# A change to a kernel

A Trainium2 kernel in Tile. Each change is traced through the code before it is run; then its result is given, and at the end why.

## The inputs

The reference program's inputs, by name, type and shape:

~~~text
x: float32 [128, 64, 768]
adj: float32 [128, 64, 64]
L0_gnn_W_left: float32 [768, 768]
L0_gnn_b_left: float32 [768]
L0_gnn_W_self: float32 [768, 768]
L0_gnn_b_self: float32 [768]
L0_gnn_W_right: float32 [768, 768]
L0_gnn_b_right: float32 [768]
L0_gnn_gamma: float32 [768]
L0_gnn_beta: float32 [768]
L1_gnn_Wq: float32 [768, 768]
L1_gnn_bq: float32 [768]
L1_gnn_Wk: float32 [768, 768]
L1_gnn_bk: float32 [768]
L1_gnn_Wv: float32 [768, 768]
L1_gnn_bv: float32 [768]
L1_gnn_beta: float32 []
~~~

## The kernel

This version passes the check below.

~~~python
import math
from collections import deque
from contextlib import ExitStack
from functools import partial
import concourse.bass as bass
import concourse.tile as tile
from concourse import mybir
from concourse.masks import make_identity
from concourse._compat import with_exitstack
F32 = mybir.dt.float32
AF = mybir.ActivationFunctionType
ALU = mybir.AluOpType
AX = mybir.AxisListType
PSUM = bass.MemoryType.PSUM
P = 128
B, L, D = 128, 64, 768
H, HD = 12, 64
KC = D // P
HC = KC // 2
HALF = D // 2
T = 4
NTOK = T * P
HTOK = NTOK // 2
NBLK = B * L // NTOK
HP = H // 2
NHG = HC
MASKED = -9000000000000000.0
ORDER = (1, 2, 6, 5, 7, 4, 3)
@with_exitstack
def gnn_two_layers(ctx: ExitStack, tc, x, adj, wl, bl, ws, bs, wr, br, gamma, beta,
                   wq, bq, wk, bk, wv, bv, abeta, out):
    nc = tc.nc
    const = ctx.enter_context(tc.tile_pool(name="const", bufs=1))
    x1_p = ctx.enter_context(tc.tile_pool(name="x1_p", bufs=3 * T))
    tp = ctx.enter_context(tc.tile_pool(name="tp", bufs=2))
    l0 = ctx.enter_context(tc.tile_pool(name="l0", bufs=1))
    l0t = ctx.enter_context(tc.tile_pool(name="l0t", bufs=T))
    tmp = ctx.enter_context(tc.tile_pool(name="tmp", bufs=2))
    wst = ctx.enter_context(tc.tile_pool(name="wst", bufs=4))
    st = ctx.enter_context(tc.tile_pool(name="st", bufs=2))
    ps_st = ctx.enter_context(tc.tile_pool(name="ps_st", bufs=2, space=PSUM))
    ps_tr = ctx.enter_context(tc.tile_pool(name="ps_tr", bufs=2, space=PSUM))
    ps_mm = ctx.enter_context(tc.tile_pool(name="ps_mm", bufs=2, space=PSUM))
    x_t = x.rearrange("b l d -> (b l) d").rearrange("(n t p) d -> n t p d", t=T, p=P)
    adj_t = adj.rearrange("b l m -> (b l) m").rearrange("(n t p) m -> n p t m", t=T, p=P)
    out_t = out.rearrange("b l d -> (b l) d").rearrange("(n t p) d -> n t p d", t=T, p=P)
    def row(v, name):
        t = const.tile([P, D], F32, tag=name, name=name)
        nc.scalar.dma_start(out=t, in_=v.partition_broadcast(P))
        return t
    def column(v, name):
        t = const.tile([P, KC], F32, tag=name, name=name)
        nc.scalar.dma_start(out=t, in_=v.rearrange("(c p) -> p c", p=P))
        return t
    bias = {"s": row(bs, "bs"), "l": row(bl, "bl"), "r": row(br, "br")}
    gamma_b = row(gamma, "gamma")
    beta_b = row(beta, "beta")
    bias["v"] = row(bv, "bv")
    bias["q"], bias["k"] = column(bq, "bq"), column(bk, "bk")
    abeta_c = const.tile([P, 1], F32, tag="abeta", name="abeta")
    nc.scalar.dma_start(out=abeta_c, in_=abeta.partition_broadcast(P))
    ident = const.tile([P, P], F32, tag="ident", name="ident")
    make_identity(nc, ident)
    ident_g = const.tile([P, L], F32, tag="ident_g", name="ident_g")
    nc.vector.tensor_add(ident_g, ident[:, 0:L], ident[:, L:P])
    side = const.tile([P, 2, L], F32, tag="side", name="side")
    nc.gpsimd.memset(side, 1.0)
    for half in range(2):
        for g in range(2):
            sign = 1 if half == g else -1
            nc.gpsimd.affine_select(
                out=side[half * L : (half + 1) * L, g, :], in_=side[half * L : (half + 1) * L, g, :],
                compare_op=ALU.is_gt, fill=0.0, base=0, pattern=[[-sign, L]], channel_multiplier=sign,
            )
    def quarters(w):
        return w[:, 0:HC, 0:HALF], w[:, 0:HC, HALF:D], w[:, HC:KC, 0:HALF], w[:, HC:KC, HALF:D]
    pieces = {}
    qk_d = tc.dram_tile([NHG, 7, P, 2, HC, P], F32, name="qk_d")
    with tc.tile_pool(name="prep", bufs=1) as prep:
        for nm, w in (("s", ws), ("l", wl), ("r", wr), ("v", wv), ("q", wq), ("k", wk)):
            w_pce = w.rearrange("(c p) e -> p c e", p=P)
            wt = prep.tile([P, KC, D], F32, tag="w", name=f"w_{nm}")
            nc.sync.dma_start(out=wt, in_=w_pce)
            b11, b12, b21, b22 = quarters(wt)
            tt = [prep.tile([P, HC, HALF], F32, tag=f"t{i}", name=f"t{i}_{nm}") for i in range(4)]
            nc.vector.tensor_tensor(tt[0], b12, b11, ALU.subtract)
            nc.vector.tensor_tensor(tt[1], b22, tt[0], ALU.subtract)
            nc.vector.tensor_tensor(tt[2], b22, b12, ALU.subtract)
            nc.vector.tensor_tensor(tt[3], b21, tt[1], ALU.subtract)
            if nm in "slrv":
                d = tc.dram_tile([4, P, HC, HALF], F32, name=f"d_{nm}")
                for i in range(4):
                    nc.sync.dma_start(out=d[i], in_=tt[i])
                q11, _, q21, q22 = quarters(w_pce)
                pieces[nm] = {1: q11, 2: q21, 3: q22, 5: d[0], 6: d[1], 7: d[2], 4: d[3]}
            else:
                sbuf = {1: b11, 2: b21, 3: b22, 5: tt[0], 6: tt[1], 7: tt[2], 4: tt[3]}
                for i, t in sbuf.items():
                    for hg in range(NHG):
                        nc.sync.dma_start(out=qk_d[hg, i - 1, :, "qk".index(nm)], in_=t[:, :, hg * P : (hg + 1) * P])
    l1 = ctx.enter_context(tc.tile_pool(name="l1", bufs=1))
    l1s = ctx.enter_context(tc.tile_pool(name="l1s", bufs=2))
    blocks = {}
    steps = deque()
    def later(key, *fs):
        steps.extend((key, f) for f in fs)
    def step():
        if steps:
            steps.popleft()[1]()
    def settle(key):
        while any(k == key for k, _ in steps):
            step()
    def transposed(src, xT, t):
        for c0 in range(0, KC, 3):
            ps = ps_tr.tile([P, 4, P], F32, tag="tr", name="ps_x")
            for c in range(3):
                nc.tensor.transpose(ps[:, c, :], src[:, (c0 + c) * P : (c0 + c + 1) * P], ident)
            nc.scalar.copy(xT[:, c0 : c0 + 3, t * P : (t + 1) * P], ps[:, 0:3, :])
    def combined(xT):
        a11, a12 = xT[:, 0:HC, 0:HTOK], xT[:, HC:KC, 0:HTOK]
        a21, a22 = xT[:, 0:HC, HTOK:NTOK], xT[:, HC:KC, HTOK:NTOK]
        s1, s2, s4 = (tp.tile([P, HC, HTOK], F32, tag=f"S{i}", name=f"S{i}") for i in (1, 2, 4))
        nc.gpsimd.tensor_tensor(s1, a21, a22, ALU.add)
        nc.gpsimd.tensor_tensor(a21, a11, a21, ALU.subtract)
        nc.gpsimd.tensor_tensor(s2, s1, a11, ALU.subtract)
        nc.gpsimd.tensor_tensor(s4, a12, s2, ALU.subtract)
        return {1: a11, 2: a12, 3: s4, 4: a22, 5: s1, 6: s2, 7: a21}
    def moments(key, tiles, eps):
        mv = st.tile([P, T, 2], F32, tag="mv", name="mv")
        std = st.tile([P, T], F32, tag="std", name="std")
        rstd = st.tile([P, T], F32, tag="rstd", name="rstd")
        def one(t):
            stats = st.tile([P, 2, 6], F32, tag="stats", name="stats")
            for h in range(2):
                nc.vector.bn_stats(stats[:, h, :], tiles[t][:, h * HALF : (h + 1) * HALF])
            nc.vector.bn_aggr(mv[:, t, :], stats.rearrange("p h s -> p (h s)"))
        def root():
            nc.vector.tensor_scalar_add(std, mv[:, :, 1], eps)
            nc.scalar.activation(std, std, AF.Sqrt)
        later(key, *[partial(one, t) for t in range(T)], root)
        later(key, lambda: nc.vector.reciprocal(rstd, std))
        return [(mv[:, t, 0:1], rstd[:, t : t + 1]) for t in range(T)]
    def seven(width, factors, first, last):
        X, Y, u = {}, {}, {}
        for i in ORDER:
            for j in range(2):
                if i == 1:
                    X[j] = ps_st.tile([P, 512], F32, tag="X", name="ps_X")
                if i in (2, 5):
                    Y[j] = ps_st.tile([P, 512], F32, tag="Y", name="ps_Y")
                ps = (X if i in (1, 6, 7, 4) else Y)[j][:, 0:width]
                fs = factors(i, j)
                for k, (a, b) in enumerate(fs):
                    nc.tensor.matmul(ps, lhsT=a, rhs=b, start=(k == 0 and i in (1, 2, 5)), stop=(k == len(fs) - 1),
                                     skip_group_check=True)
                if i == 1:
                    u[j, 1] = first(j, 0, ps)
                elif i == 2:
                    last(j, 0, 0, ps, u[j, 1])
                elif i == 6:
                    u[j, 2] = first(j, 1, ps)
                elif i == 7:
                    u[j, 3] = first(j, 1, ps)
                    last(j, 1, 1, Y[j][:, 0:width], u[j, 3])
                elif i == 4:
                    last(j, 1, 0, ps, None)
                elif i == 3:
                    last(j, 0, 1, ps, u[j, 2])
                step()
    def by_tokens(nm, S, last):
        wt = {}
        def factors(i, j):
            if j == 0:
                wt[i] = wst.tile([P, HC, HALF], F32, tag="w", name=f"w{nm}")
                nc.sync.dma_start(out=wt[i], in_=pieces[nm][i])
            return [(S[i][:, k, j * P : (j + 1) * P], wt[i][:, k, :]) for k in range(HC)]
        def first(j, b, ps):
            u = tmp.tile([P, HALF], F32, tag=f"u{b}", name="u", bufs=4 if b else 2)
            nc.vector.tensor_tensor(u, ps, bias[nm][:, b * HALF : (b + 1) * HALF], ALU.add)
            return u
        seven(HALF, factors, first, lambda j, m, n, ps, part: last(2 * m + j, n, ps, part))
    def loads(n):
        blk = blocks[n] = {}
        blk["x"] = [x1_p.tile([P, D], F32, tag="x1", name=f"x1_{n}_{t}") for t in range(T)]
        for t in range(T):
            nc.sync.dma_start(out=blk["x"][t], in_=x_t[n, t])
        blk["at"] = tmp.tile([P, T, L], F32, tag="adj", name=f"adj_{n}", bufs=3)
        nc.sync.dma_start(out=blk["at"], in_=adj_t[n])
    def attention0(n):
        blk = blocks[n]
        at = blk["at"]
        xT = tp.tile([P, KC, NTOK], F32, tag="xT", name=f"hT_{n}")
        for t in range(T):
            transposed(blk["x"][t], xT, t)
        u = ps_mm.tile([P, T, L], F32, tag="mm", name=f"u_{n}")
        for t in range(T):
            for c in range(KC):
                for g in range(2):
                    tok = slice(t * P + g * L, t * P + (g + 1) * L)
                    nc.tensor.matmul(u[g * L : (g + 1) * L, t, :], lhsT=xT[:, c, tok], rhs=xT[:, c, tok],
                                     start=(c == 0), stop=(c == KC - 1))
        blk["S"] = combined(xT)
        def bc(v):
            return v[:, :, None].to_broadcast([P, T, L])
        a = l0.tile([P, T, L], F32, tag="a", name=f"a_{n}")
        a2 = l0.tile([P, T, 2, L], F32, tag="a2", name=f"a2_{n}")
        dg = st.tile([P, T], F32, tag="dg", name=f"dg_{n}")
        blk["a2"], blk["dg"] = a2, dg
        z = st.tile([P, T], F32, tag="z0", name="z0")
        def shifted():
            mx = st.tile([P, T], F32, tag="mx0", name="mx0")
            nc.vector.tensor_reduce(mx, u, AX.X, ALU.max)
            nc.vector.tensor_tensor(a, u, bc(mx), ALU.subtract)
            nc.scalar.activation(a, a, AF.Exp, scale=1.0 / math.sqrt(D))
        def masked():
            nc.vector.tensor_reduce(z, a, AX.X, ALU.add)
            nc.vector.tensor_tensor(a, a, at, ALU.mult)
        def normed():
            d = st.tile([P, T], F32, tag="d0", name="d0")
            nc.vector.tensor_reduce(d, a, AX.X, ALU.add)
            nc.vector.scalar_tensor_tensor(d, z, 1e-10, d, ALU.mult, ALU.add)
            rd = st.tile([P, T], F32, tag="rd0", name="rd0")
            nc.vector.reciprocal(rd, d)
            for c in range(2):
                nc.vector.tensor_tensor(a2[:, :, c, :], a, bc(rd), ALU.mult)
        def diagonal():
            nc.vector.tensor_tensor(a, a2[:, :, 0, :], ident_g[:, None, :].to_broadcast([P, T, L]), ALU.mult)
            nc.vector.tensor_reduce(dg, a, AX.X, ALU.add)
        shifted()
        later(("a", n), masked, normed, diagonal)
    def sides(n):
        blk = blocks[n]
        settle(("a", n))
        aps = ps_tr.tile([P, T, P], F32, tag="tr", name="ps_a")
        for t in range(T):
            nc.tensor.transpose(aps[:, t, :], blk["a2"][:, t].rearrange("p c m -> p (c m)"), ident)
        aT = l0.tile([P, T, P], F32, tag="aT", name=f"aT_{n}")
        nc.vector.tensor_tensor(aT, aps, side.rearrange("p g l -> p (g l)")[:, None, :].to_broadcast([P, T, P]),
                                ALU.mult)
        blk["aT"] = aT
    def self_part(n):
        blk = blocks[n]
        o = [l0t.tile([P, D], F32, tag="o", name=f"o_{n}_{t}") for t in range(T)]
        def last(t, h, ps, part):
            cols = slice(h * HALF, (h + 1) * HALF)
            nc.vector.tensor_tensor(o[t][:, cols], ps, bias["s"][:, cols] if part is None else part, ALU.add)
        by_tokens("s", blk["S"], last)
        blk["o"] = o
    def side_part(n, nm):
        blk = blocks[n]
        if nm == "l":
            blk["lr"] = [l0t.tile([P, 2, D], F32, tag="lr", name=f"lr_{n}_{t}") for t in range(T)]
        lr = blk["lr"]
        def last(t, h, ps, part):
            cols = slice(h * HALF, (h + 1) * HALF)
            for g in range(2):
                rows = slice(g * L, (g + 1) * L)
                half = g if nm == "l" else 1 - g
                nc.vector.tensor_tensor(lr[t][half * L : (half + 1) * L, g, cols], ps[rows],
                                        bias[nm][rows, cols] if part is None else part[rows], ALU.add)
        by_tokens(nm, blk["S"], last)
    def context0(n):
        blk = blocks[n]
        xt, o, dg = blk["x"], blk["o"], blk["dg"]
        for t in range(T):
            for h in range(2):
                cols = slice(h * HALF, (h + 1) * HALF)
                ps = ps_mm.tile([P, 512], F32, tag="mm", name="ps_ctx")
                for g in range(2):
                    nc.tensor.matmul(ps[g * L : (g + 1) * L, 0:HALF], lhsT=blk["aT"][:, t, g * L : (g + 1) * L],
                                     rhs=blk["lr"][t][:, g, cols], start=True, stop=True)
                nc.vector.scalar_tensor_tensor(o[t][:, cols], o[t][:, cols], dg[:, t : t + 1], ps[:, 0:HALF],
                                               ALU.mult, ALU.add)
        key = ("o", n)
        def affine(t, mean, rstd):
            nc.vector.scalar_tensor_tensor(o[t], o[t], mean, gamma_b, ALU.subtract, ALU.mult)
        def affine2(t, mean, rstd):
            nc.vector.scalar_tensor_tensor(o[t], o[t], rstd, beta_b, ALU.mult, ALU.add)
        def residual(t):
            nc.vector.scalar_tensor_tensor(o[t], o[t], 0.0, xt[t], ALU.max, ALU.add)
        def norm(t, mean, rstd):
            nc.vector.tensor_scalar(xt[t], o[t], mean, rstd, ALU.subtract, ALU.mult)
        for t, mr in enumerate(moments(key, o, 1e-12)):
            later(key, partial(affine, t, *mr), partial(affine2, t, *mr), partial(residual, t))
        for t, mr in enumerate(moments(key, o, 1e-5)):
            later(key, partial(norm, t, *mr))
    def transposed1(n):
        blk = blocks[n]
        settle(("o", n))
        xT = tp.tile([P, KC, NTOK], F32, tag="xT", name=f"xT_{n}")
        for t in range(T):
            transposed(blk["x"][t], xT, t)
        blk["S"] = combined(xT)
        at = blk["at"]
        m8 = l0.tile([P, T, L], F32, tag="m8", name=f"m8_{n}")
        nc.vector.tensor_scalar(m8, at, 0.0, 1.0 / math.sqrt(HD), ALU.is_gt, ALU.mult)
        add = l0.tile([P, T, L], F32, tag="add", name=f"add_{n}")
        off = l0.tile([P, T, L], F32, tag="a", name="off")
        nc.vector.tensor_scalar(off, at, 0.0, MASKED, ALU.is_le, ALU.mult)
        nc.vector.tensor_scalar(add, at, 0.0, abeta_c, ALU.max, ALU.mult)
        nc.vector.tensor_add(add, add, off)
        blk["m8"], blk["add"] = m8, add
    def values(n):
        blk = blocks[n]
        v = l1.tile([P, T, 2, HP, HD], F32, tag="v", name=f"v_{n}")
        blk["v"] = v
        def last(t, h, ps, part):
            def pairs(a):
                return a.rearrange("p (j r d) -> p r j d", r=2, d=HD)
            add = pairs(bias["v"][:, h * HALF : (h + 1) * HALF] if part is None else part)
            for r in range(2):
                for g in range(2):
                    rows = slice(g * L, (g + 1) * L)
                    nc.vector.tensor_tensor(v[r * L : (r + 1) * L, t, g, h * 3 : (h + 1) * 3, :],
                                            pairs(ps)[rows, r], add[rows, r], ALU.add)
        by_tokens("v", blk["S"], last)
    def scores(n, hg):
        blk = blocks[n]
        S = blk["S"]
        qk = [l1.tile([P, 2, NTOK], F32, tag=nm, name=nm) for nm in "qk"]
        wt = {}
        def factors(i, j):
            if j == 0:
                wt[i] = wst.tile([P, 2, HC, P], F32, tag="w", name="wqk")
                nc.sync.dma_start(out=wt[i], in_=qk_d[hg, i - 1])
            return [(wt[i][:, j, k, :], S[i][:, k, :]) for k in range(HC)]
        def first(j, b, ps):
            u = tmp.tile([P, HTOK], F32, tag=f"u{b}", name="uqk", bufs=4 if b else 2)
            c = b * HC + hg
            nc.scalar.activation(u, ps, AF.Identity, bias=bias["qk"[j]][:, c : c + 1])
            return u
        def last(j, m, h, ps, part):
            dst = qk[j][:, h, m * HTOK : (m + 1) * HTOK]
            if part is None:
                nc.scalar.activation(dst, ps, AF.Identity, bias=bias["qk"[j]][:, h * HC + hg : h * HC + hg + 1])
            else:
                nc.vector.tensor_tensor(dst, ps, part, ALU.add)
        seven(HTOK, factors, first, last)
        q, k = qk
        s = l1s.tile([P, T, 2, 2, L], F32, tag="s", name="s")
        sc = [ps_mm.tile([P, T, 2, L], F32, tag="mm", name=f"sc{r}") for r in range(2)]
        for t in range(T):
            for c in range(2):
                for r in range(2):
                    rows = slice(r * HD, (r + 1) * HD)
                    for g in range(2):
                        tok = slice(t * P + g * L, t * P + (g + 1) * L)
                        nc.tensor.matmul(sc[r][g * L : (g + 1) * L, t, c, :], lhsT=q[rows, c, tok],
                                         rhs=k[rows, c, tok], start=True, stop=True)
        m8, add = blk["m8"], blk["add"]
        for r in range(2):
            nc.vector.tensor_tensor(s[:, :, :, r, :], sc[r], m8[:, :, None, :].to_broadcast([P, T, 2, L]), ALU.mult)
        s4 = s.rearrange("p t c r m -> p t (c r) m")
        s8 = s.rearrange("p t c r m -> p (t c r) m")
        mx = st.tile([P, T * 4], F32, tag="mx1", name="mx1")
        z = st.tile([P, T * 4], F32, tag="z1", name="z1")
        rz = st.tile([P, T * 4], F32, tag="rz1", name="rz1")
        def per_row(v):
            return v[:, :, None].to_broadcast([P, T * 4, L])
        def exponentials():
            nc.vector.tensor_tensor(s8, s8, per_row(mx), ALU.subtract)
            nc.scalar.activation(s8, s8, AF.Exp)
        def sums():
            nc.vector.tensor_reduce(z, s8, AX.X, ALU.add)
            nc.vector.reciprocal(rz, z)
        later(("s", n, hg),
              lambda: nc.vector.tensor_tensor(s4, s4, add[:, :, None, :].to_broadcast([P, T, 4, L]), ALU.add),
              lambda: nc.vector.tensor_reduce(mx, s8, AX.X, ALU.max),
              exponentials, lambda: None, sums,
              lambda: nc.vector.tensor_tensor(s8, s8, per_row(rz), ALU.mult))
        blk[hg] = s
    def attend(n, hg):
        blk = blocks[n]
        xt, v = blk["x"], blk["v"]
        settle(("s", n, hg))
        e = blk.pop(hg)
        eT = l1.tile([P, T, 2, P], F32, tag="eT", name="eT")
        for t0 in range(0, T, 2):
            ps = ps_tr.tile([P, 4, P], F32, tag="tr", name="ps_e")
            for t in range(2):
                for c in range(2):
                    nc.tensor.transpose(ps[:, 2 * t + c, :], e[:, t0 + t, c].rearrange("p r m -> p (r m)"), ident)
            nc.scalar.copy(eT[:, t0 : t0 + 2].rearrange("p t c i -> p (t c) i"), ps)
        y = [ps_mm.tile([P, T, 2, HD], F32, tag="mm", name=f"ps_y{r}") for r in range(2)]
        for t in range(T):
            for c in range(2):
                for r in range(2):
                    rows = slice(r * L, (r + 1) * L)
                    for g in range(2):
                        cols = slice(g * L, (g + 1) * L)
                        nc.tensor.matmul(y[r][cols, t, c, :], lhsT=eT[rows, t, c, cols],
                                         rhs=v[rows, t, g, hg + c * HC, :], start=True, stop=True)
        for t in range(T):
            res = xt[t].rearrange("p (c k r d) -> p r c k d", c=2, k=HC, r=2)
            for r in range(2):
                nc.vector.tensor_add(res[:, r, :, hg, :], res[:, r, :, hg, :], y[r][:, t])
    def finish(n):
        xt = blocks[n]["x"]
        def norm(t, mean, rstd):
            nc.vector.tensor_scalar(xt[t], xt[t], mean, rstd, ALU.subtract, ALU.mult)
            nc.sync.dma_start(out=out_t[n, t], in_=xt[t])
        for t, mr in enumerate(moments(("f", n), xt, 1e-5)):
            later(("f", n), partial(norm, t, *mr))
        del blocks[n]
    def layer0(n, before_left=lambda: None):
        self_part(n)
        before_left()
        side_part(n, "l")
        sides(n)
        if n > 0 and n + 1 < NBLK:
            loads(n + 1)
        side_part(n, "r")
        context0(n)
    loads(0)
    loads(1)
    attention0(0)
    layer0(0)
    attention0(1)
    for n in range(NBLK):
        if n > 0:
            attend(n - 1, 2)
            finish(n - 1)
        if n + 1 < NBLK:
            layer0(n + 1, lambda: transposed1(n))
        else:
            transposed1(n)
        values(n)
        scores(n, 0)
        if n + 2 < NBLK:
            attention0(n + 2)
        scores(n, 1)
        attend(n, 0)
        scores(n, 2)
        attend(n, 1)
    attend(NBLK - 1, 2)
    finish(NBLK - 1)
    settle(("f", NBLK - 1))
_INS = ["x", "adj", "L0_gnn_W_left", "L0_gnn_b_left", "L0_gnn_W_self", "L0_gnn_b_self", "L0_gnn_W_right",
        "L0_gnn_b_right", "L0_gnn_gamma", "L0_gnn_beta", "L1_gnn_Wq", "L1_gnn_bq", "L1_gnn_Wk", "L1_gnn_bk",
        "L1_gnn_Wv", "L1_gnn_bv", "L1_gnn_beta"]
_TRANSPOSED = ("L0_gnn_W_left", "L0_gnn_W_self", "L0_gnn_W_right")
def kernel(**inputs):
    import numpy as _np
    import concourse.bacc as _bacc
    import concourse.tile as _tile
    from concourse import mybir as _mybir
    from concourse.bass_utils import run_bass_kernel_spmd as _run
    nc = _bacc.Bacc("TRN2", target_bir_lowering=False, num_devices=1)
    arrays, args = {}, []
    for name in _INS:
        a = _np.asarray(inputs[name])
        if name in _TRANSPOSED:
            a = a.T
        a = _np.ascontiguousarray(a).reshape(a.shape or (1,))
        arrays[f"in_{name}_dram"] = a
        args.append(nc.dram_tensor(f"in_{name}_dram", a.shape, _mybir.dt.from_np(a.dtype), kind="ExternalInput").ap())
    out = nc.dram_tensor("out_0_dram", (B, L, D), F32, kind="ExternalOutput").ap()
    with _tile.TileContext(nc) as tc:
        gnn_two_layers(tc, *args, out)
    r = _run(nc, [arrays], core_ids=[0])
    return r.results[0]["out_0_dram"]
~~~

## The check

Each version is built for the chip and then run in the instruction-level simulator with its race detector on. The run must end, and the outputs must be finite and agree with the reference within bounds. A version can fail by a data race, a semaphore race, a deadlock, NaN or inf, wrong values, a read of memory that it has not written, or a refusal by the build. The simulator fills memory that was never written with NaN and refuses most reads of bytes that still belong to an earlier tile. Tile gives a tile its slot at its first write; tiles of one tag take their slots in the order in which the code first writes them, while other ready work may be reordered; a deadlock over slots is found when the kernel is built.

## Change 1, to the kernel above

~~~diff
--- before.py
+++ after.py
@@ -46,16 +46,13 @@
     out_t = out.rearrange("b l d -> (b l) d").rearrange("(n t p) d -> n t p d", t=T, p=P)
     def row(v, name):
         t = const.tile([P, D], F32, tag=name, name=name)
-        nc.scalar.dma_start(out=t, in_=v.partition_broadcast(P))
+        nc.sync.dma_start(out=t, in_=v.partition_broadcast(P))
         return t
     def column(v, name):
         t = const.tile([P, KC], F32, tag=name, name=name)
         nc.scalar.dma_start(out=t, in_=v.rearrange("(c p) -> p c", p=P))
         return t
-    bias = {"s": row(bs, "bs"), "l": row(bl, "bl"), "r": row(br, "br")}
-    gamma_b = row(gamma, "gamma")
-    beta_b = row(beta, "beta")
-    bias["v"] = row(bv, "bv")
+    bias, affine_of = {}, {}
     bias["q"], bias["k"] = column(bq, "bq"), column(bk, "bk")
     abeta_c = const.tile([P, 1], F32, tag="abeta", name="abeta")
     nc.scalar.dma_start(out=abeta_c, in_=abeta.partition_broadcast(P))
@@ -72,34 +69,6 @@
                 out=side[half * L : (half + 1) * L, g, :], in_=side[half * L : (half + 1) * L, g, :],
                 compare_op=ALU.is_gt, fill=0.0, base=0, pattern=[[-sign, L]], channel_multiplier=sign,
             )
-    def quarters(w):
-        return w[:, 0:HC, 0:HALF], w[:, 0:HC, HALF:D], w[:, HC:KC, 0:HALF], w[:, HC:KC, HALF:D]
-    pieces = {}
-    qk_d = tc.dram_tile([NHG, 7, P, 2, HC, P], F32, name="qk_d")
-    with tc.tile_pool(name="prep", bufs=1) as prep:
-        for nm, w in (("s", ws), ("l", wl), ("r", wr), ("v", wv), ("q", wq), ("k", wk)):
-            w_pce = w.rearrange("(c p) e -> p c e", p=P)
-            wt = prep.tile([P, KC, D], F32, tag="w", name=f"w_{nm}")
-            nc.sync.dma_start(out=wt, in_=w_pce)
-            b11, b12, b21, b22 = quarters(wt)
-            tt = [prep.tile([P, HC, HALF], F32, tag=f"t{i}", name=f"t{i}_{nm}") for i in range(4)]
-            nc.vector.tensor_tensor(tt[0], b12, b11, ALU.subtract)
-            nc.vector.tensor_tensor(tt[1], b22, tt[0], ALU.subtract)
-            nc.vector.tensor_tensor(tt[2], b22, b12, ALU.subtract)
-            nc.vector.tensor_tensor(tt[3], b21, tt[1], ALU.subtract)
-            if nm in "slrv":
-                d = tc.dram_tile([4, P, HC, HALF], F32, name=f"d_{nm}")
-                for i in range(4):
-                    nc.sync.dma_start(out=d[i], in_=tt[i])
-                q11, _, q21, q22 = quarters(w_pce)
-                pieces[nm] = {1: q11, 2: q21, 3: q22, 5: d[0], 6: d[1], 7: d[2], 4: d[3]}
-            else:
-                sbuf = {1: b11, 2: b21, 3: b22, 5: tt[0], 6: tt[1], 7: tt[2], 4: tt[3]}
-                for i, t in sbuf.items():
-                    for hg in range(NHG):
-                        nc.sync.dma_start(out=qk_d[hg, i - 1, :, "qk".index(nm)], in_=t[:, :, hg * P : (hg + 1) * P])
-    l1 = ctx.enter_context(tc.tile_pool(name="l1", bufs=1))
-    l1s = ctx.enter_context(tc.tile_pool(name="l1s", bufs=2))
     blocks = {}
     steps = deque()
     def later(key, *fs):
@@ -110,6 +79,41 @@
     def settle(key):
         while any(k == key for k, _ in steps):
             step()
+    weights = {"s": ws, "l": wl, "r": wr, "v": wv, "q": wq, "k": wk}
+    pieces = {}
+    qk_d = tc.dram_tile([NHG, 7, P, 2, HC, P], F32, name="qk_d")
+    start = ExitStack()
+    prep = start.enter_context(tc.tile_pool(name="prep", bufs=7))
+    def prepare(nm, quarter_pool, sum_pool):
+        w = weights[nm].rearrange("(c p) e -> p c e", p=P)
+        src = {(0, 0): w[:, 0:HC, 0:HALF], (0, 1): w[:, 0:HC, HALF:D],
+               (1, 0): w[:, HC:KC, 0:HALF], (1, 1): w[:, HC:KC, HALF:D]}
+        b = {}
+        for q in ((0, 0), (1, 0), (0, 1), (1, 1)):
+            b[q] = quarter_pool.tile([P, HC, HALF], F32, tag="w", name=f"b{q[0]}{q[1]}_{nm}")
+            nc.sync.dma_start(out=b[q], in_=src[q])
+        t5, t6, t4 = (sum_pool.tile([P, HC, HALF], F32, tag="w", name=f"t{i}_{nm}") for i in (5, 6, 4))
+        in_sbuf = {1: b[0, 0], 2: b[1, 0], 3: b[1, 1], 5: t5, 6: t6, 7: b[0, 1], 4: t4}
+        key = ("w", nm)
+        if nm in "slrv":
+            d = tc.dram_tile([4, P, HC, HALF], F32, name=f"d_{nm}")
+            pieces[nm] = {1: src[0, 0], 2: src[1, 0], 3: src[1, 1], 5: d[0], 6: d[1], 7: d[2], 4: d[3]}
+        def store(i):
+            if nm in "slrv":
+                if i in (5, 6, 7, 4):
+                    nc.scalar.dma_start(out=pieces[nm][i], in_=in_sbuf[i])
+            else:
+                for hg in range(NHG):
+                    nc.scalar.dma_start(out=qk_d[hg, i - 1, :, "qk".index(nm)],
+                                        in_=in_sbuf[i][:, :, hg * P : (hg + 1) * P])
+        def formed(i, out, left, right):
+            nc.vector.tensor_tensor(out, left, right, ALU.subtract)
+            store(i)
+        later(key, partial(formed, 5, t5, b[0, 1], b[0, 0]), partial(formed, 6, t6, b[1, 1], t5),
+              partial(formed, 7, b[0, 1], b[1, 1], b[0, 1]), partial(formed, 4, t4, b[1, 0], t6))
+        if nm in "qk":
+            later(key, lambda: store(1), lambda: store(2), lambda: store(3))
+        return in_sbuf
     def transposed(src, xT, t):
         for c0 in range(0, KC, 3):
             ps = ps_tr.tile([P, 4, P], F32, tag="tr", name="ps_x")
@@ -126,9 +130,10 @@
         nc.gpsimd.tensor_tensor(s4, a12, s2, ALU.subtract)
         return {1: a11, 2: a12, 3: s4, 4: a22, 5: s1, 6: s2, 7: a21}
     def moments(key, tiles, eps):
-        mv = st.tile([P, T, 2], F32, tag="mv", name="mv")
-        std = st.tile([P, T], F32, tag="std", name="std")
-        rstd = st.tile([P, T], F32, tag="rstd", name="rstd")
+        k = len(tiles)
+        mv = st.tile([P, k, 2], F32, tag="mv", name="mv")
+        std = st.tile([P, k], F32, tag="std", name="std")
+        rstd = st.tile([P, k], F32, tag="rstd", name="rstd")
         def one(t):
             stats = st.tile([P, 2, 6], F32, tag="stats", name="stats")
             for h in range(2):
@@ -137,9 +142,9 @@
         def root():
             nc.vector.tensor_scalar_add(std, mv[:, :, 1], eps)
             nc.scalar.activation(std, std, AF.Sqrt)
-        later(key, *[partial(one, t) for t in range(T)], root)
+        later(key, *[partial(one, t) for t in range(k)], root)
         later(key, lambda: nc.vector.reciprocal(rstd, std))
-        return [(mv[:, t, 0:1], rstd[:, t : t + 1]) for t in range(T)]
+        return [(mv[:, t, 0:1], rstd[:, t : t + 1]) for t in range(k)]
     def seven(width, factors, first, last):
         X, Y, u = {}, {}, {}
         for i in ORDER:
@@ -167,10 +172,10 @@
                 elif i == 3:
                     last(j, 0, 1, ps, u[j, 2])
                 step()
-    def by_tokens(nm, S, last):
-        wt = {}
+    def by_tokens(nm, S, last, in_sbuf=None):
+        wt = dict(in_sbuf or {})
         def factors(i, j):
-            if j == 0:
+            if i not in wt:
                 wt[i] = wst.tile([P, HC, HALF], F32, tag="w", name=f"w{nm}")
                 nc.sync.dma_start(out=wt[i], in_=pieces[nm][i])
             return [(S[i][:, k, j * P : (j + 1) * P], wt[i][:, k, :]) for k in range(HC)]
@@ -238,15 +243,15 @@
         nc.vector.tensor_tensor(aT, aps, side.rearrange("p g l -> p (g l)")[:, None, :].to_broadcast([P, T, P]),
                                 ALU.mult)
         blk["aT"] = aT
-    def self_part(n):
+    def self_part(n, in_sbuf):
         blk = blocks[n]
         o = [l0t.tile([P, D], F32, tag="o", name=f"o_{n}_{t}") for t in range(T)]
         def last(t, h, ps, part):
             cols = slice(h * HALF, (h + 1) * HALF)
             nc.vector.tensor_tensor(o[t][:, cols], ps, bias["s"][:, cols] if part is None else part, ALU.add)
-        by_tokens("s", blk["S"], last)
+        by_tokens("s", blk["S"], last, in_sbuf)
         blk["o"] = o
-    def side_part(n, nm):
+    def side_part(n, nm, in_sbuf):
         blk = blocks[n]
         if nm == "l":
             blk["lr"] = [l0t.tile([P, 2, D], F32, tag="lr", name=f"lr_{n}_{t}") for t in range(T)]
@@ -258,7 +263,7 @@
                 half = g if nm == "l" else 1 - g
                 nc.vector.tensor_tensor(lr[t][half * L : (half + 1) * L, g, cols], ps[rows],
                                         bias[nm][rows, cols] if part is None else part[rows], ALU.add)
-        by_tokens(nm, blk["S"], last)
+        by_tokens(nm, blk["S"], last, in_sbuf)
     def context0(n):
         blk = blocks[n]
         xt, o, dg = blk["x"], blk["o"], blk["dg"]
@@ -273,9 +278,9 @@
                                                ALU.mult, ALU.add)
         key = ("o", n)
         def affine(t, mean, rstd):
-            nc.vector.scalar_tensor_tensor(o[t], o[t], mean, gamma_b, ALU.subtract, ALU.mult)
+            nc.vector.scalar_tensor_tensor(o[t], o[t], mean, affine_of["gamma"], ALU.subtract, ALU.mult)
         def affine2(t, mean, rstd):
-            nc.vector.scalar_tensor_tensor(o[t], o[t], rstd, beta_b, ALU.mult, ALU.add)
+            nc.vector.scalar_tensor_tensor(o[t], o[t], rstd, affine_of["beta"], ALU.mult, ALU.add)
         def residual(t):
             nc.vector.scalar_tensor_tensor(o[t], o[t], 0.0, xt[t], ALU.max, ALU.add)
         def norm(t, mean, rstd):
@@ -302,7 +307,7 @@
         blk["m8"], blk["add"] = m8, add
     def values(n):
         blk = blocks[n]
-        v = l1.tile([P, T, 2, HP, HD], F32, tag="v", name=f"v_{n}")
+        v = l1_p.tile([P, T, 2, HP, HD], F32, tag="v", name=f"v_{n}")
         blk["v"] = v
         def last(t, h, ps, part):
             def pairs(a):
@@ -314,10 +319,10 @@
                     nc.vector.tensor_tensor(v[r * L : (r + 1) * L, t, g, h * 3 : (h + 1) * 3, :],
                                             pairs(ps)[rows, r], add[rows, r], ALU.add)
         by_tokens("v", blk["S"], last)
-    def scores(n, hg):
+    def scores(n, hg, pool=None):
         blk = blocks[n]
         S = blk["S"]
-        qk = [l1.tile([P, 2, NTOK], F32, tag=nm, name=nm) for nm in "qk"]
+        qk = [l1_p.tile([P, 2, NTOK], F32, tag=nm, name=nm) for nm in "qk"]
         wt = {}
         def factors(i, j):
             if j == 0:
@@ -337,7 +342,7 @@
                 nc.vector.tensor_tensor(dst, ps, part, ALU.add)
         seven(HTOK, factors, first, last)
         q, k = qk
-        s = l1s.tile([P, T, 2, 2, L], F32, tag="s", name="s")
+        s = (pool or l1s_p).tile([P, T, 2, 2, L], F32, tag="lr" if pool else "s", name="s")
         sc = [ps_mm.tile([P, T, 2, L], F32, tag="mm", name=f"sc{r}") for r in range(2)]
         for t in range(T):
             for c in range(2):
@@ -369,20 +374,20 @@
               exponentials, lambda: None, sums,
               lambda: nc.vector.tensor_tensor(s8, s8, per_row(rz), ALU.mult))
         blk[hg] = s
-    def attend(n, hg):
+    def attend(n, hg, tiles=range(T)):
         blk = blocks[n]
         xt, v = blk["x"], blk["v"]
         settle(("s", n, hg))
-        e = blk.pop(hg)
-        eT = l1.tile([P, T, 2, P], F32, tag="eT", name="eT")
-        for t0 in range(0, T, 2):
+        e = blk[hg]
+        eT = l1_p.tile([P, T, 2, P], F32, tag="eT", name="eT")
+        for t0 in tiles[::2]:
             ps = ps_tr.tile([P, 4, P], F32, tag="tr", name="ps_e")
             for t in range(2):
                 for c in range(2):
                     nc.tensor.transpose(ps[:, 2 * t + c, :], e[:, t0 + t, c].rearrange("p r m -> p (r m)"), ident)
             nc.scalar.copy(eT[:, t0 : t0 + 2].rearrange("p t c i -> p (t c) i"), ps)
         y = [ps_mm.tile([P, T, 2, HD], F32, tag="mm", name=f"ps_y{r}") for r in range(2)]
-        for t in range(T):
+        for t in tiles:
             for c in range(2):
                 for r in range(2):
                     rows = slice(r * L, (r + 1) * L)
@@ -390,38 +395,60 @@
                         cols = slice(g * L, (g + 1) * L)
                         nc.tensor.matmul(y[r][cols, t, c, :], lhsT=eT[rows, t, c, cols],
                                          rhs=v[rows, t, g, hg + c * HC, :], start=True, stop=True)
-        for t in range(T):
+        for t in tiles:
             res = xt[t].rearrange("p (c k r d) -> p r c k d", c=2, k=HC, r=2)
             for r in range(2):
                 nc.vector.tensor_add(res[:, r, :, hg, :], res[:, r, :, hg, :], y[r][:, t])
-    def finish(n):
+    def finish(n, tiles=range(T)):
         xt = blocks[n]["x"]
         def norm(t, mean, rstd):
             nc.vector.tensor_scalar(xt[t], xt[t], mean, rstd, ALU.subtract, ALU.mult)
             nc.sync.dma_start(out=out_t[n, t], in_=xt[t])
-        for t, mr in enumerate(moments(("f", n), xt, 1e-5)):
+        for t, mr in zip(tiles, moments(("f", n), [xt[t] for t in tiles], 1e-5)):
             later(("f", n), partial(norm, t, *mr))
-        del blocks[n]
     def layer0(n, before_left=lambda: None):
-        self_part(n)
+        self_part(n, None)
         before_left()
-        side_part(n, "l")
+        side_part(n, "l", None)
         sides(n)
-        if n > 0 and n + 1 < NBLK:
+        if n + 1 < NBLK:
             loads(n + 1)
-        side_part(n, "r")
+        side_part(n, "r", None)
         context0(n)
     loads(0)
+    in_sbuf = prepare("s", prep, prep)
+    bias["s"] = row(bs, "bs")
+    attention0(0)
+    settle(("w", "s"))
     loads(1)
-    attention0(0)
-    layer0(0)
+    in_sbuf_l = prepare("l", wst, prep)
+    bias["l"] = row(bl, "bl")
+    self_part(0, in_sbuf)
+    settle(("w", "l"))
+    in_sbuf_r = prepare("r", prep, wst)
+    bias["r"] = row(br, "br")
+    side_part(0, "l", in_sbuf_l)
+    settle(("w", "r"))
+    sides(0)
+    affine_of["gamma"] = row(gamma, "gamma")
+    affine_of["beta"] = row(beta, "beta")
+    bias["v"] = row(bv, "bv")
+    side_part(0, "r", in_sbuf_r)
+    context0(0)
     attention0(1)
-    for n in range(NBLK):
+    for nm in "vqk":
+        prepare(nm, prep, prep)
+    layer0(1)
+    for nm in "vqk":
+        settle(("w", nm))
+    start.close()
+    l1_p = ctx.enter_context(tc.tile_pool(name="l1", bufs=1))
+    l1s_p = ctx.enter_context(tc.tile_pool(name="l1s", bufs=2))
+    for n in range(NBLK - 1):
         if n > 0:
             attend(n - 1, 2)
             finish(n - 1)
-        if n + 1 < NBLK:
-            layer0(n + 1, lambda: transposed1(n))
+            layer0(n + 1, partial(transposed1, n))
         else:
             transposed1(n)
         values(n)
@@ -432,9 +459,21 @@
         attend(n, 0)
         scores(n, 2)
         attend(n, 1)
-    attend(NBLK - 1, 2)
-    finish(NBLK - 1)
-    settle(("f", NBLK - 1))
+    n = NBLK - 1
+    transposed1(n)
+    scores(n, 0)
+    attend(n - 1, 2)
+    finish(n - 1)
+    scores(n, 1)
+    scores(n, 2, l0t)
+    values(n)
+    for hg in range(NHG):
+        settle(("s", n, hg))
+    for tiles in (range(0, 2), range(2, 4)):
+        for hg in range(NHG):
+            attend(n, hg, tiles)
+        finish(n, tiles)
+        settle(("f", n))
 _INS = ["x", "adj", "L0_gnn_W_left", "L0_gnn_b_left", "L0_gnn_W_self", "L0_gnn_b_self", "L0_gnn_W_right",
         "L0_gnn_b_right", "L0_gnn_gamma", "L0_gnn_beta", "L1_gnn_Wq", "L1_gnn_bq", "L1_gnn_Wk", "L1_gnn_bk",
         "L1_gnn_Wv", "L1_gnn_bv", "L1_gnn_beta"]
~~~

### Trace

1. The diff, hunk by hunk.
 - `row` moves from the scalar queue to the sync queue. `bias` and `affine_of` begin empty.
 - The old `prep` block (bufs=1, tags `w`, `t0`..`t3`) goes. `l1` and `l1s` open later.
 - `prepare` is new: four quarter tiles and three sums, all tag `w`, from `prep` (bufs=7) or `wst` (bufs=4). Subtractions and stores are queued through `later`.
 - `moments` takes its tile count from `tiles`.
 - `by_tokens`, `self_part` and `side_part` take `in_sbuf`.
 - `affine` and `affine2` read `affine_of`.
 - `values`, `scores` and `attend` use `l1_p` and `l1s_p`. `scores` may take `l0t` tag `lr`. `attend` and `finish` take `tiles`.
 - The driver prepares s, l, r around block 0, then v, q, k around `layer0(1)`, closes `prep`, and runs the last block apart.

2. Rows. `bias["s"]`, `["l"]` and `["r"]` are each loaded before the part that reads them. `affine_of` is filled before `context0(0)` queues `affine`. `bias["v"]` is loaded before `values(0)`. Each reader follows its DMA in the trace, so Tile carries the dependency.

3. Algebra of `prepare`. Old: t0=b12-b11, t1=b22-t0, t2=b22-b12, t3=b21-t1. New: t5=b01-b00, t6=b11-t5, b01=b11-b01 in place, t4=b10-t6. Formed 7 overwrites `b01` only after formed 5 has read it, and formed 6 and 4 do not read `b01`. All operands are SBUF tiles on the vector engine, starting at partition 0. The in-place subtract uses the same pattern for input and output. The values match.

4. Slots for s. Quarters b00, b10, b01, b11 are written by DMA in the call, then t5, t6, t4 in `settle(("w", "s"))`: seven first writes on seven slots of `prep`. `attention0(0)` in between only appends its three steps behind them. This fits exactly.

5. Slots for l. The quarters take the four `wst` slots; the sums go to `prep`, which s fills. In `self_part(0, in_sbuf)` the queue is masked, normed, diagonal, then l's four. t5_l is reached after (i=2, j=1), when piece 1 of s has had its last matmul; t6_l after (6,0), with piece 2 finished at (2,1); t4_l after (5,0), with piece 6 finished at (6,1). Each waits only on work traced earlier. Closed.

6. Slots for r. Quarters need four `prep` slots: 7 minus the three l sums is 4, and all of s is released after `self_part`. The r sums go to `wst`, held by l's quarters. t5_r is reached after (1,0) of `side_part(0, "l")`, while b00_l is still read at (1,1). Does this lock? The (1,1) matmuls read S and b00_l and write an X bank; none depends on t5_r, so the scheduler can put them first. t6_r similarly waits for b10_l at (2,1), and t4_r for the next quarter, b01_l, at (7,1). The l matmuls read t5_l, t6_l and t4_l, already formed, and their drains are independent vector work. A late write, but no cycle.

7. Slots for v, q, k. The driver runs `for nm in "vqk":` with `prepare(nm, prep, prep)`. Inside, the first writes are the DMAs `nc.sync.dma_start(out=b[q], in_=src[q])`, issued in the call. The sums are only named there; their first writes sit in `later(key, partial(formed, 5, t5, ...))`. Nothing in the loop calls `step` or `settle`; the first step comes inside `layer0(1)`, behind the `("o", 0)` and `("a", 1)` steps.
 So the code order of first writes in tag `w` of `prep` is: b_v ×4, b_q ×4, b_k ×4, then t5_v, t6_v, t4_v, then q's and k's sums. There are seven slots. After r and l release theirs, writes 1 to 7 are b00, b10, b01, b11 of v and b00, b10, b01 of q. Write 8 is b11_q.

8. What would free a slot for b11_q? b00_v is read by formed 5 of v alone, which writes t5_v, a new tile of the same tag and thirteenth in order. b10_v needs formed 4, b01_v formed 5 and 7, b11_v formed 6 and 7. Formed 6 reads t5_v, and formed 4 reads t6_v. Formed 7 writes no new tile, but it overwrites b01_v after formed 5's read, so it also waits for t5_v. For q, b00 and b01 are read by formed 5 of q, which needs t5_q and b01_q; b10 by formed 4; and all three go to stores as well. None of the seven can be released before t5_v or t5_q gets a slot.

9. Could reordering escape? Tiles of one tag are first written in code order, so t5_v stands behind b11_q and all four of b_k. b11_q waits for a release; every release waits for t5_v or a later sum; t5_v waits behind b11_q. Even letting t5_v compete at once would not help once seven quarters hold the seven slots. Other ready work, such as block 0's norm and the transposes of block 1, touches no tile of `prep`. The cycle closes on every schedule, and it is a slot cycle that the build sees.

10. The remaining places. `scores(n, 2, l0t)`: s takes 4×2×2×64×4 = 4096 bytes in a `lr` slot of 2×768×4 = 6144; the last `lr` reads are in `context0(NBLK - 1)`, earlier. `attend` with `tiles` writes and reads the same half of `eT` and `y`. In the last block, s slots of `l1s` go (n-1,2), (n,0), then (n,1) after `attend(n - 1, 2)`: two suffice. In the loop, n=0 takes the `else` and calls `transposed1(0)`, since `layer0(1)` ran before; n=1..14 run `layer0(n + 1)`, so blocks 2..15 are covered. `settle(("w", nm))` for v, q, k precedes `start.close()`.

11. Weighing. The only fault found is step 7: twelve quarter loads in front of the first sum on seven slots, with each release depending on a sum of the same tag. It is certain and precedes any run. The late writes of step 6 resolve by reordering. The forecast is a deadlock over slots of `prep`, reported when the kernel is built.

Verdict before the run: it deadlocks (chance of passing: 6 in 100).

### Result

The version deadlocked.

~~~text
DeadlockException: Deadlock detected!
Tile m8_1_2242 (needed by I-2243, InstTensorScalarPtr from kernel.py::301) is waiting for a slot of tag 'm8' of pool 'l0' (bufs=1); all of that tag's slots are held by m8_0_1236.
Tile add_1_2244 (needed by I-2247, InstTensorScalarPtr from kernel.py::305) is waiting for a slot of tag 'add' of pool 'l0' (bufs=1); all of that tag's slots are held by add_0_1238.
Tile x1_3_0_2350 (needed by I-2354, InstDMACopy from kernel.py::191) is waiting for a slot of tag 'x1' of pool 'x1_p' (bufs=12); all of that tag's slots are held by x1_0_0_113, x1_0_1_114, x1_0_2_115, x1_0_3_116, x1_1_0_250, x1_1_1_251, x1_1_2_252, x1_1_3_253, x1_2_0_985, x1_2_1_986, x1_2_2_987, x1_2_3_988.
Tile b11_q_717 (needed by I-718, InstDMACopy from kernel.py::94) is waiting for a slot of tag 'w' of pool 'prep' (bufs=7); all of that tag's slots are held by b00_q_711, b00_v_699, b01_q_715, b01_v_703, b10_q_713, b10_v_701, b11_v_705.
Tile adj_4_3603 (needed by I-3604, InstDMACopy from kernel.py::193) is waiting for a slot of tag 'adj' of pool 'tmp' (bufs=3); all of that tag's slots are held by adj_1_258, adj_2_993, adj_3_2358.
If the tiles on a line above must be live at the same time, raise bufs= for their tag or give some of them another tag.
  line 497, in kernel: with _tile.TileContext(nc) as tc:
~~~

## Trying a fix

Steps 7 to 9 found this fault: b11_q_717 is the eighth first write, and the message's seven quarters of v and q hold all of `prep`'s bufs=7. A repair must trace one matrix's sums and stores before the next matrix's quarters.

~~~diff
--- before.py
+++ after.py
@@ -439,4 +439,6 @@
     for nm in "vqk":
         prepare(nm, prep, prep)
+        if nm != "k":
+            settle(("w", nm))
     layer0(1)
     for nm in "vqk":
~~~

The first writes become four quarters and three sums per matrix. Seven slots hold one matrix, and the next one's quarters wait only for traced subtractions and stores. The steps of k still run inside `layer0(1)`, where no other `prep` tile is written. Settling v also brings forward the steps of `("o", 0)` and `("a", 1)`, whose inputs are already traced. The waits for m8, x1 and adj look like consequences. The remaining risk is a value fault or race in the rebuilt last block, hidden so far. Chance of passing: 90 in 100.

The patched version passed the check.

The run confirms that the slot cycle is gone and that the last block builds and agrees with the reference; the patched version was not run on a chip. The patch cures the fault. It gives up stepping v's and q's sums within `layer0(1)`. The `before_left` hook might be another place to settle and prepare. "A repair must trace" is too strong: enough `bufs` for all the quarters and a sum, if SBUF holds them, would also break the cycle.

## Why change 1 failed

The rule is the stated one that tiles of one tag are first written in code order, and a write that is only queued through `later` has its place where its step is traced, not where its tile is named. Before the change, each pass of the loop wrote its sums and stores at once, ahead of the next weight's load, and the sums had the tags `t0` to `t3`, apart from `w`.

On a chip. The build stops while the instructions are being ordered, so no program exists and nothing reaches a chip.

The trace in hindsight. Step 7 decided it: twelve loads precede the first sum. Steps 8 and 9 hold too: no holder can be released before a sum of the same tag, and code order keeps that sum behind the waiting quarter. The doubt of step 6, whether r's sums lock on `wst`, is settled for this build: no `wst` line appears, and the patched version keeps those lines and passes. The other four waiting lines were not forecast, but they need no second cause, since the patched version touches none of those tiles' lines. The claims of step 10 about the last block agree with the pass of the patched version, though no run tested each of them alone.

To carry over. When loads are issued at once but the work that frees them is queued for later and first writes tiles of the same tag, list the tag's first writes in code order across all calls made before the queue advances, and check that the freeing writes come before the slots run out.
